# A change to a kernel

A Trainium2 kernel in raw Bass. Each change is traced through the code before it is run; then its result is given, and at the end why.

## The inputs

From the reference program:

~~~python
kernel_name = 'mk_decoder_preln_d4_seqx_r4_ed7d3e'
~~~

The reference program's inputs, by name, type and shape:

~~~text
x: float32 [16, 128, 256]
ctx_1024: float32 [16, 128, 256]
mask_BxS2_bf1: bool [16, 128]
L0_attn_Wq: float32 [768, 256]
L0_attn_bq: float32 [768]
L0_attn_gq: float32 [16]
L0_attn_bq_ln: float32 [16]
L0_attn_keys: float32 [32, 64, 16]
L0_attn_values: float32 [32, 64, 32]
L0_attn_Wres: float32 [32, 16]
L0_attn_bres: float32 [32]
L0_attn_Wmem: float32 [64, 32]
L0_attn_bmem: float32 [64]
L0_attn_Wo: float32 [256, 1024]
L0_attn_g_out: float32 [256]
L0_attn_b_out: float32 [256]
L0_xattn_Wk: float32 [256, 256]
L0_xattn_Wv: float32 [256, 256]
L0_xattn_bv: float32 [256]
L0_xattn_Wq: float32 [256, 256]
L0_xattn_bq: float32 [256]
L0_xattn_Wo: float32 [256, 256]
L0_xattn_bo: float32 [256]
L0_ffn_router_weight: float32 [32, 256]
L0_ffn_router_bias: float32 [32]
L0_ffn_gate_w: float32 [32, 128, 256]
L0_ffn_up_w: float32 [32, 128, 256]
L0_ffn_down_w: float32 [32, 256, 128]
L0_ffn_shared_gate_w: float32 [256, 256]
L0_ffn_shared_up_w: float32 [256, 256]
L0_ffn_shared_down_w: float32 [256, 256]
L1_attn_W_in: float32 [256, 1024]
L1_attn_conv_w: float32 [512, 1, 4]
L1_attn_conv_b: float32 [512]
L1_attn_W_xproj: float32 [512, 33]
L1_attn_W_dt: float32 [1, 512]
L1_attn_b_dt: float32 [512]
L1_attn_A_log: float32 [512, 16]
L1_attn_D: float32 [512]
L1_attn_W_out: float32 [512, 256]
L1_attn_norm_w: float32 [256]
L1_xattn_gm: float32 [256]
L1_xattn_bm: float32 [256]
L1_xattn_gl: float32 [256]
L1_xattn_bl: float32 [256]
L1_xattn_Wq: float32 [256, 1024]
L1_xattn_Wk: float32 [256, 1024]
L1_xattn_Wv: float32 [256, 1024]
L1_xattn_Wo: float32 [1024, 256]
L1_ffn_kernel: bfloat16 [256, 256]
L1_ffn_input_scale: float32 [1]
L1_ffn_kernel_scale: float32 [1]
L1_ffn_bias: bfloat16 [256]
L2_attn_Wq: float32 [256, 256]
L2_attn_Wk: float32 [256, 256]
L2_attn_Wv: float32 [256, 256]
L2_xattn_Wq: float32 [256, 256]
L2_xattn_bq: float32 [256]
L2_xattn_Wk: float32 [256, 256]
L2_xattn_bk: float32 [256]
L2_xattn_Wv: float32 [256, 256]
L2_xattn_bv: float32 [256]
L2_xattn_Wo: float32 [256, 256]
L2_xattn_bo: float32 [256]
L2_ffn_gate_W: float32 [256, 8]
L2_ffn_gate_b: float32 [8]
L2_ffn_W1: float32 [8, 256, 1024]
L2_ffn_b1: float32 [8, 1024]
L2_ffn_W2: float32 [8, 1024, 256]
L2_ffn_b2: float32 [8, 256]
L3_attn_w_in: float32 [256, 256]
L3_attn_b_in: float32 [256]
L3_attn_conv_w: float32 [256, 256, 3]
L3_attn_conv_b: float32 [256]
L3_attn_A_log: float32 [256, 16]
L3_attn_D: float32 [256]
L3_attn_w_B: float32 [16, 256]
L3_attn_b_B: float32 [16]
L3_attn_w_C: float32 [16, 256]
L3_attn_b_C: float32 [16]
L3_attn_w_d1: float32 [16, 256]
L3_attn_b_d1: float32 [16]
L3_attn_w_d2: float32 [256, 16]
L3_attn_b_d2: float32 [256]
L3_attn_w_out: float32 [256, 256]
L3_attn_b_out: float32 [256]
L3_xattn_Wq: float32 [256, 256]
L3_xattn_bq: float32 [256]
L3_xattn_Wkv: float32 [256, 512]
L3_xattn_bkv: float32 [512]
L3_xattn_Wproj: float32 [256, 256]
L3_xattn_bproj: float32 [256]
L3_ffn_wi: float32 [1024, 256]
L3_ffn_bi: float32 [1024]
L3_ffn_wo: float32 [256, 1024]
L3_ffn_bo: float32 [256]
L3_ffn_lora_A: float32 [8, 16, 256]
L3_ffn_lora_B: float32 [8, 1024, 16]
L3_ffn_gate_w: float32 [8, 256]
L3_ffn_gate_b: float32 [8]
~~~

## The kernel

This version passes the check below. Parts that the changes do not touch are left out, as marked.

~~~python
from contextlib import ExitStack
import numpy as np
import concourse.bass as bass
from concourse import mybir
F32 = mybir.dt.float32
BF16 = mybir.dt.bfloat16
FP8 = mybir.dt.float8e4
U32 = mybir.dt.uint32
U8 = mybir.dt.uint8
ALU = mybir.AluOpType
ACT = mybir.ActivationFunctionType
AX = mybir.AxisListType
P = 128
# ... lines 14 to 18 left out
GT = GROUP * P
BANK = 512
# ... lines 21 to 23 left out
class Signal:
    def __init__(self, totals, sem, num, per):
        self.totals, self.sem, self.num, self.per, self.base = totals, sem, num, per, totals.get(num, 0)
    def up(self, by=1):
        self.totals[self.num] = self.totals.get(self.num, 0) + by
        return self.sem, by
    def at(self, turn, part=None):
        return self.sem, self.base + turn * self.per + (self.per if part is None else part + 1)
class Fills:
    def __init__(self, s, name, banks, by):
        self.banks, self.by = banks, by
        self.full = s.flag(name + "_full")
        self.gone = {e: s.flag(f"{name}_emptied_{e}") for e in sorted(set(by))}
    def bank(self, n):
        return self.banks[n % len(self.banks)]
    def filled(self, n):
        return self.full.at(n)
    def done(self, n):
        return self.gone[self.by[n % len(self.by)]].up()
    def emptied(self, n):
        e = self.by[n % len(self.by)]
        rounds, left = divmod(n, len(self.by))
        return self.gone[e].at(rounds * self.by.count(e) + self.by[:left + 1].count(e) - 1)
    def before(self, n):
        return [self.emptied(n - len(self.banks))] if n >= len(self.banks) else []
class Planned(Fills):
    def __init__(self, s, name, banks, plan):
        super().__init__(s, name, banks, [e for _, e in plan])
        self.number = {what: n for n, (what, _) in enumerate(plan)}
    def __getitem__(self, what):
        return self.number[what]
class Core:
    def __init__(self, nc, ctx, W):
        self.nc, self.ctx, self.W = nc, ctx, W
        self.twins = [ctx.enter_context(nc.psum_tensor(f"bank{n}", [P, 2, BANK], F32)) for n in range(4)]
        self.banks = [twin[:, n, :] for twin in self.twins for n in range(2)]
# ... lines 60 to 71 left out
        at = self.low
# ... lines 73 to 84 left out
        self.tiles, self.loads = {}, 0
# ... lines 86 to 88 left out
        at = self.c.low if self.side == "low" else self.c.high - self.size
# ... lines 90 to 108 left out
class Stage:
    def __init__(self, c, name, low=0, high=0):
        self.c, self.name = c, name
        self.at, self.end = c.low + low, c.high - high
        self.sems = []
    def sb(self, name, shape, dt=F32):
        at = self.at
# ... lines 116 to 118 left out
    def flag(self, name, per=1):
# ... lines 120 to 122 left out
        return Signal(self.c.totals, sem, num, per)
# ... lines 124 to 139 left out
        self.sums, self.moments = s.flag(name + "_sums"), s.flag(name + "_moments")
# ... lines 141 to 180 left out
def one_head(c, s, w, name, cross):
# ... lines 182 to 186 left out
    qT, kT = [s.sb(f"qT{n}", [P, KC, GT]) for n in range(2)], [s.sb(f"kT{n}", [P, KC, GT]) for n in range(2)]
    v = [s.sb(f"v{n}", [P, GROUP, D]) for n in range(2)]
    prob, pT, oT = s.sb("prob", [P, GROUP, P]), s.sb("pT", [P, GROUP, P]), s.sb("oT", [P, KC, GT])
# ... lines 190 to 192 left out
    front = Fills(s, "front", c.banks[0:4], "av")
# ... lines 194 to 198 left out
    flat = lambda t: t[:, :, :].rearrange("p b k -> p (b k)")
    row = lambda n: X[:, n, :]
# ... lines 201 to 299 left out
    def scalar(what, g):
# ... lines 301 to 311 left out
        elif what in ("qk0", "qk1"):
# ... lines 313 to 315 left out
            if cross:
                act.activation(qT[g % 2][:, m, :], front.bank(n)[:, :], ACT.Identity, bias=bqs[:, m:m + 1], scale=D ** -0.5).then_inc(*front.done(n))
            else:
                act.activation(qT[g % 2][:, m, :], front.bank(n)[:, :], ACT.Copy, scale=D ** -0.5).then_inc(*front.done(n))
# ... lines 320 to 332 left out
        elif what == "flip" and not cross:
# ... lines 334 to 337 left out
            act.copy(flat(pT), late.bank(n)[:, :]).then_inc(*late.done(n))
# ... lines 339 to 342 left out
    def vector(what, g):
# ... lines 344 to 386 left out
        elif what == "flip" and cross:
# ... lines 388 to 391 left out
            dve.tensor_copy(flat(pT), late.bank(n)[:, :]).then_inc(*late.done(n))
# ... lines 393 to 436 left out
def many_heads(c, s, w, name, heads=16, hd=16):
# ... lines 438 to 444 left out
    one = s.sb("one", [P, 2, 2 * hd])
    prob = [[s.sb(f"prob{n}{j}", [P, 4, P]) for j in range(4)] for n in range(2)]
    pT = [[s.sb(f"pT{n}{j}", [P, 4, P]) for j in range(4)] for n in range(2)]
# ... lines 448 to 452 left out
    row = lambda n: X[:, n, :]
# ... lines 454 to 481 left out
    score = [Fills(s, f"score{j}", [c.banks[j]], "a") for j in range(4)]
    flip = Fills(s, "flip", c.banks[4:6], "av")
    mix = Fills(s, "mix", c.banks[6:7], "v")
    def tensor(what, n):
# ... lines 486 to 523 left out
        elif what == "score":
# ... lines 525 to 529 left out
            for j in range(4):
                for gone in score[j].before(n):
                    pe.wait_ge(*gone)
            for m in range(KC):
                for parity in range(2):
                    for j in range(4):
                        at, strip = 2 * m + parity, slice(32 * j, 32 * j + 32)
                        t = pe.matmul(score[j].bank(n)[:, at * P:(at + 1) * P], q[g % 2][parity][strip, m, cols], kT[g % 2][strip, m, cols],
                                      start=True, stop=True)
                        if at == 3:
                            t.then_inc(*score[j].full.up())
        elif what == "flip":
# ... lines 542 to 544 left out
            pe.wait_ge(*score[j].emptied(u))
# ... lines 546 to 548 left out
        elif what == "mix":
# ... lines 550 to 552 left out
            if b == 0:
                pe.wait_ge(*side.emptied(side["value", 2 * g]))
                pe.wait_ge(*side.emptied(side["value", 2 * g + 1]))
# ... lines 556 to 559 left out
            for m in range(KC):
                for total in range(2):
                    cols = slice((2 * total + m) * P, (2 * total + m + 1) * P)
                    for parity in range(2):
                        for j in range(4):
                            weight = one[:, parity, :] if total else v[g % 2][:, b, 8 * m + 2 * j + parity, :]
                            t = pe.matmul(mix.bank(n)[32 * j:32 * j + 32, cols], weight, pT[n % 2][j][:, 2 * m + parity, :],
# ... lines 567 to 576 left out
    def empty_turn(engine, copy, n):
        g, k = divmod(n, 4)
        at = side["turn", n]
        if g:
            engine.wait_ge(*side.filled(side["value", 2 * g - 1]))
        engine.wait_ge(*side.filled(at))
        copy((xT if k < KC else cT)[:, k % KC, :], side.bank(at)[:, :]).then_inc(*side.done(at))
    def empty_value(engine, copy, n):
        g, half = divmod(n, 2)
        at = side["value", n]
        engine.wait_ge(*side.filled(at))
        made = side.bank(at)[:, :].rearrange("p (b h r e) -> p b h r e", b=2, r=2, e=hd)
        to = v[g % 2][:, 2 * half:2 * half + 2, :, :].rearrange("p b (h r) e -> p b h r e", r=2)
        for b in range(2):
            for parity in range(2):
                t = copy(to[:, b, :, parity, parity * hd:parity * hd + hd], made[:, b, :, parity, :])
        t.then_inc(*side.done(at))
    def empty_flip(engine, copy, n):
# ... lines 595 to 598 left out
        copy(pT[u % 2][j][:, :, :].rearrange("p i k -> p (i k)"), flip.bank(n)[:, :]).then_inc(*flip.done(n))
    def scalar(what, n):
# ... lines 601 to 604 left out
        elif what == "q":
# ... lines 606 to 608 left out
            for parity in range(2):
                t = act.activation(q[g % 2][parity][:, m, :], side.bank(at)[:, :], ACT.Identity, bias=bq[:, parity, m:m + 1], scale=mask[:, parity:parity + 1])
            t.then_inc(*side.done(at))
        elif what == "value" and n % 2 == 0:
            empty_value(act, act.copy, n)
        elif what == "soft":
            for j in range(4):
# ... lines 616 to 618 left out
                for i in range(4):
                    t = act.activation(prob[n % 2][j][:, i, :], score[j].bank(n)[:, i * P:(i + 1) * P], ACT.Exp, bias=top[:, j, i:i + 1])
                t.then_inc(*score[j].done(n))
        elif what == "flip" and n % 2 == 0:
            empty_flip(act, act.copy, n)
    def vector(what, n):
        if what == "begin":
# ... lines 626 to 632 left out
            for parity in range(2):
                dve.memset(one[:, parity, parity * hd:(parity + 1) * hd], 1.0)
            t = dve.tensor_scalar(mask[:, :], mask[:, :], hd ** -0.5, None, ALU.mult)
# ... lines 636 to 655 left out
        elif what == "value" and n % 2:
            empty_value(dve, dve.tensor_copy, n)
        elif what == "soft":
            for j in range(4):
                dve.wait_ge(*score[j].filled(n))
                dve.tensor_reduce(top[:, j, :], score[j].bank(n)[:, :].rearrange("p (i k) -> p i k", i=4), AX.X, ALU.max, negate=True).then_inc(*topped.up())
# ... lines 662 to 690 left out
def perceiver(c, s, w, name, heads=16, hd=64):
    nc, X = c.nc, c.X
    pe, act, dve, pool = nc.tensor, nc.scalar, nc.vector, nc.gpsimd
    HB, UNITS = 8, 4 * NSEQ
# ... lines 695 to 700 left out
    qT, kT = [s.sb(f"qT{n}", [P, HB, P]) for n in range(2)], [s.sb(f"kT{n}", [P, HB, 2 * P]) for n in range(2)]
    v = [s.sb(f"v{n}", [P, 2, heads * hd]) for n in range(2)]
    masked, prob = [s.sb(f"masked{n}", [P, 4, 2 * P]) for n in range(2)], [s.sb(f"prob{n}", [P, 4, 2 * P]) for n in range(3)]
    low, total, inv = s.sb("low", [P, 2, 4]), s.sb("total", [P, 3, 4]), s.sb("inv", [P, 3, 4])
    pT = [s.sb(f"pT{n}", [P, 2, 2, P]) for n in range(4)]
# ... lines 706 to 710 left out
    row = lambda n: X[:, n, :]
    def order():
# ... lines 713 to 721 left out
        for i in range(UNITS + 4):
# ... lines 723 to 730 left out
            if i < UNITS:
                yield "score", i
# ... lines 733 to 748 left out
    side = Planned(s, "side", c.banks[7:8], [(step, emptier[step[0]][step[1] % len(emptier[step[0]])]) for step in order() if step[0] in emptier])
    score = [Fills(s, f"score{j}", c.banks[2 * j:2 * j + 2], "v") for j in range(2)]
    flip = Fills(s, "flip", c.banks[4:6], "av")
    def tensor(what, n):
# ... lines 753 to 791 left out
        elif what == "v":
            a, part = divmod(n, 4)
            half, cols = part // 2, slice(part % 2 * BANK, (part % 2 + 1) * BANK)
# ... lines 795 to 800 left out
        elif what == "score":
# ... lines 802 to 805 left out
            for j in range(2):
                for gone in score[j].before(n):
                    pe.wait_ge(*gone)
            for i in range(2):
                m = 2 * part + i
                for j in range(2):
                    strip = slice(j * hd, (j + 1) * hd)
                    t = pe.matmul(score[j].bank(n)[:, i * 2 * P:(i + 1) * 2 * P], qT[a % 2][strip, m, :], kT[a % 2][strip, m, :], start=True, stop=True)
                    if i == 1:
                        t.then_inc(*score[j].full.up())
# ... lines 816 to 824 left out
        elif what == "mix":
# ... lines 826 to 833 left out
            for i in range(2):
                m, cols = 2 * part + i, slice((2 * (part % 2) + i) * P, (2 * (part % 2) + i + 1) * P)
                for half in range(2):
                    for j in range(2):
                        h = 2 * m + j
                        t = pe.matmul(c.banks[6][j * hd:(j + 1) * hd, cols], v[a % 2][:, half, h * hd:(h + 1) * hd], pT[(2 * n + i) % 4][:, half, j, :],
# ... lines 840 to 851 left out
        at = side["k", n]
# ... lines 853 to 856 left out
        at = side["v", n]
# ... lines 858 to 861 left out
    def empty_flip(engine, copy, n):
# ... lines 863 to 865 left out
        copy(pT[n % 4][:, :, :, :].rearrange("p a j k -> p (a j k)"), flip.bank(n)[:, :]).then_inc(*flip.done(n))
    def scalar(what, n):
        if what == "begin":
            act.wait_ge(*w.ready)
        elif what == "turn":
            at = side[what, n]
            act.wait_ge(*side.filled(at))
            for k in range(KC):
                for part in range(2):
                    t = act.activation(kvT[n % 2][:, k, part * P:(part + 1) * P], side.bank(at)[:, (2 * k + part) * P:(2 * k + part + 1) * P], ACT.Identity,
                                       bias=w["affine"][:, 2 * part + 1, k:k + 1], scale=w["affine"][:, 2 * part, k:k + 1])
            t.then_inc(*side.done(at))
        elif what == "q":
# ... lines 879 to 881 left out
            act.activation(qT[a % 2][:, 4 * half:4 * half + 4, :].rearrange("p m t -> p (m t)"), side.bank(at)[:, :], ACT.Copy,
                           scale=-hd ** -0.5).then_inc(*side.done(at))
# ... lines 884 to 887 left out
        elif what == "soft":
            for j in range(2):
                if n >= 3 and j == 0:
                    act.wait_ge(*flip.filled(2 * (n - 3) + 1))
                act.wait_ge(*score[j].emptied(n))
                for i in range(2):
                    h = 2 * i + j
                    t = act.activation(prob[n % 3][:, h, :], masked[n % 2][:, h, :], ACT.Exp, bias=low[:, n % 2, h:h + 1], scale=-1.0,
# ... lines 896 to 899 left out
        elif what == "mix" and n % 2:
# ... lines 901 to 904 left out
            act.copy(oT[a % 2][:, 4 * pair:4 * pair + 4, :].rearrange("p m t -> p (m t)"), c.banks[6][:, :]).then_inc(*unmixed.up())
    def vector(what, n):
        if what == "begin":
            dve.wait_ge(*w.ready)
            flat = hide[:, :, :].rearrange("p b k -> p (b k)")
            dve.tensor_copy(flat, w["keep"][:, :]).then_inc(*hid.up())
# ... lines 911 to 913 left out
            dve.tensor_scalar(flat, flat, 0.0, 1e30, ALU.is_equal, ALU.mult).then_inc(*begun.up())
# ... lines 915 to 938 left out
        elif what == "soft":
            if n % 4 == 0:
                dve.wait_ge(*side.emptied(side["hide", n // 4]))
            for j in range(2):
                if n >= 2 and j == 0:
                    dve.wait_ge(*softened.at(n - 2))
                dve.wait_ge(*score[j].filled(n))
                for i in range(2):
                    h = 2 * i + j
                    t = dve.tensor_tensor_reduce(masked[n % 2][:, h, :], score[j].bank(n)[:, i * 2 * P:(i + 1) * 2 * P], hidden[n // 4 % 2][:, :], 1.0, 3e38,
                                                 ALU.add, ALU.min, low[:, n % 2, h:h + 1])
                t.then_inc(*score[j].done(n))
# ... lines 951 to 977 left out
class Scan:
    def __init__(self, c, s, w, name, units, banks, ybanks, drive):
# ... lines 980 to 984 left out
        self.spread = Fills(s, "spread", banks, "va")
# ... lines 986 to 1036 left out
    def scalar(self, what, N, dt, A, ready):
        act, n = self.c.nc.scalar, N % 16
        if what == "spread":
# ... lines 1040 to 1043 left out
            for m in range(2):
                t = act.activation(self.decay[N % 2][:, m, :], dt[:, m, :], ACT.Exp, scale=A[:, m, n:n + 1])
# ... lines 1046 to 1050 left out
    def vector(self, what, N, dtx, ready):
# ... lines 1052 to 1060 left out
        elif what == "scan":
            flat = lambda t: t[:, :, :].rearrange("p m t -> p (m t)")
# ... lines 1063 to 1066 left out
            dve.tensor_tensor_scan(flat(self.state[N % 3]), flat(self.decay[N % 2]), flat(self.drive), 0.0, ALU.mult, ALU.add).then_inc(*self.scanned.up())
# ... lines 1068 to 1079 left out
def mamba(c, s, w, name, taps=4):
# ... lines 1081 to 1091 left out
    scan = Scan(c, s, w, name, 2 * NGROUP, c.banks[4:6], c.banks[0:2], c.twins[1])
# ... lines 1093 to 1097 left out
    row = lambda n: X[:, n, :]
# ... lines 1099 to 1117 left out
    side = Planned(s, "side", c.banks[6:8], [(step, emptier[step[0]]) for step in order() if step[0] in emptier])
# ... lines 1119 to 1165 left out
    def scalar(what, n):
# ... lines 1167 to 1170 left out
        elif what == "apply":
            act.wait_ge(*norm.normed.at(n))
            for b in range(GROUP):
                t = act.activation(row(GROUP * n + b), row(GROUP * n + b), ACT.Identity, bias=back[:, b:b + 1], scale=grow[:, b:b + 1])
            t.then_inc(*moved.up())
        elif what == "turn":
# ... lines 1177 to 1181 left out
            act.activation(xT[:, k, :], side.bank(at)[:, :], ACT.Copy, scale=w["norm_w"][:, k:k + 1]).then_inc(*side.done(at))
# ... lines 1183 to 1196 left out
        elif what == "silu":
            act.wait_ge(*convolved.at(4 * n + 3))
            act.wait_ge(*side.emptied(side["gate", 4 * n + 3]))
            flat = lambda t: t[:, :, :].rearrange("p m t -> p (m t)")
            act.activation(flat(xc[n % 2]), flat(xc[n % 2]), ACT.Silu).then_inc(*silued.up())
            act.activation(flat(z[n % 2]), flat(z[n % 2]), ACT.Silu).then_inc(*shaped.up())
            act.preload_act_table_set(EXP_AND_LN)
        elif what == "delta":
            at = side[what, n]
            act.wait_ge(*side.filled(at))
            for half in range(2):
                if n >= 2 and half == 0:
                    act.wait_ge(*scan.scanned.at(16 * (2 * (n - 2) + 1) + 15))
                for m in range(2 * half, 2 * half + 2):
                    scale, bias = w["w_dt"][:, m:m + 1], w["cols"][:, m, taps + 1:taps + 2]
                    act.activation(dt[n % 2][:, m, :], side.bank(at)[:, :], ACT.Relu, bias=bias, scale=scale)
                    t = act.activation(soft[:, m, :], side.bank(at)[:, :], ACT.Abs, bias=bias, scale=scale)
                t.then_inc(*softened.up()) if half == 0 else t.then_inc(*side.done(at))
        elif what == "step":
            g, half = divmod(n, 2)
            flat = halves(soft, half).rearrange("p m t -> p (m t)")
            act.wait_ge(*side.emptied(side["delta", g]))
            act.activation(flat, flat, ACT.Exp, scale=-1.0).then_inc(*stepped.up())
            act.wait_ge(*stepped.at(n))
            act.activation(flat, flat, ACT.Ln, bias=1.0).then_inc(*placed.up())
# ... lines 1222 to 1325 left out
def sequence_ssm(c, s, w, name, taps=3, rank=16):
# ... lines 1327 to 1339 left out
    scan = Scan(c, s, w, name, NGROUP, c.banks[4:6], c.banks[0:2], c.twins[1])
# ... lines 1341 to 1344 left out
    sums, moments, cshift, croot, cback = s.flag("csums"), s.flag("cmoments"), s.flag("cshift"), s.flag("croot"), s.flag("cback")
    finished, shaped = s.flag("finished"), s.flag("shaped")
    row = lambda n: X[:, n, :]
    by_sequence = lambda t: t.rearrange("p (b t) -> p b t", b=GROUP)
    flat = lambda t: t[:, :, :].rearrange("p m t -> p (m t)")
# ... lines 1350 to 1365 left out
    side = Planned(s, "side", c.banks[6:8], [(step, emptier[step[0]]) for step in order() if step[0] in emptier])
# ... lines 1367 to 1427 left out
    def scalar(what, n):
# ... lines 1429 to 1432 left out
        elif what == "apply":
            act.wait_ge(*norm.normed.at(n))
            for b in range(GROUP):
                t = act.activation(row(GROUP * n + b), row(GROUP * n + b), ACT.Identity, bias=back[:, b:b + 1], scale=grow[:, b:b + 1])
# ... lines 1437 to 1444 left out
        elif what == "silu":
            if n >= 2:
                act.wait_ge(*side.filled(side["out", 2 * (n - 2) + 1]))
            for m in range(KC):
                at = side["conv", 2 * n + m]
                act.wait_ge(*cback.at(2 * n + m))
                for b in range(GROUP):
                    cut = slice(b * P, (b + 1) * P)
                    t = act.activation(h[n % 2][:, m, cut], side.bank(at)[:, cut], ACT.Silu, bias=cmr[m][:, b:b + 1], scale=crs[m][:, b:b + 1])
# ... lines 1454 to 1459 left out
        elif what == "delta":
# ... lines 1461 to 1465 left out
            act.activation(dt[g % 2][:, m, :], side.bank(at)[:, :], ACT.Relu, bias=w["cols"][:, m, 2:3])
            act.activation(soft[:, m, :], side.bank(at)[:, :], ACT.Abs, bias=w["cols"][:, m, 2:3]).then_inc(*side.done(at))
        elif what == "step":
            act.wait_ge(*side.emptied(side["delta", 2 * n + 1]))
            act.activation(flat(soft), flat(soft), ACT.Exp, scale=-1.0).then_inc(*stepped.up())
            act.wait_ge(*stepped.at(n))
            act.activation(flat(soft), flat(soft), ACT.Ln, bias=1.0).then_inc(*placed.up())
# ... lines 1473 to 1628 left out
def lora(c, s, w, name, experts=8, ff=1024, rank=16):
# ... lines 1630 to 1642 left out
    row = lambda n: X[:, n, :]
# ... lines 1644 to 1667 left out
    side = Planned(s, "side", c.banks[4:6], [(step, emptier[step[0]][step[1] % len(emptier[step[0]])]) for step in order() if step[0] in emptier])
    base, change = Fills(s, "base", c.banks[0:2], "a"), Fills(s, "change", c.banks[2:4], "v")
    out = Fills(s, "out", c.banks[6:8], "v")
    def tensor(what, n):
# ... lines 1672 to 1697 left out
        elif what == "up":
            g, m = divmod(n, FC)
            cols = slice(m * P, (m + 1) * P)
# ... lines 1701 to 1721 left out
        at = side["turn", n]
# ... lines 1723 to 1726 left out
    def scalar(what, n):
# ... lines 1728 to 1734 left out
        elif what == "up":
# ... lines 1736 to 1742 left out
            act.activation(h1[:, m, :], base.bank(n)[:, :], ACT.Relu, bias=w["bi"][:, m:m + 1]).then_inc(*base.done(n))
# ... lines 1744 to 1844 left out
def fp8_linear(c, s, w, name):
# ... lines 1846 to 1859 left out
    turn, out = Fills(s, "turn", c.banks[0:4], "a"), Fills(s, "out", c.banks[4:8], "a")
    row = lambda n: X[:, n, :]
# ... lines 1862 to 1905 left out
    def scalar(what, n):
        if what == "begin":
            act.wait_ge(*begun.at(1))
        elif what == "quantize":
            size, scale, value = quantized_from(n)
# ... lines 1911 to 1914 left out
            act.activation(pick[:, 0:size], value, ACT.Abs, scale=scale).then_inc(*sized.up())
# ... lines 1916 to 1927 left out
        elif what == "out":
# ... lines 1929 to 1932 left out
            act.activation(yb[g % 2][:, b, :], out.bank(n)[:, 0:D], ACT.Copy, scale=prod[:, 0:1]).then_inc(*out.done(n))
    def vector(what, n):
# ... lines 1935 to 1947 left out
        elif what == "quantize":
            size, scale, value = quantized_from(n)
# ... lines 1950 to 1955 left out
            dve.tensor_scalar(small8[n % 2][:, 0:size], value, scale, None, ALU.mult, saturate=False).then_inc(*cast.up())
            dve.tensor_scalar(big8[:, 0:size], value, scale, 0.5, ALU.mult, ALU.mult, saturate=False).then_inc(*spilled.up())
# ... lines 1958 to 1980 left out
class Lists:
    def __init__(self, c, s, w, side, hot, one, experts, picks, tiles):
        self.c, self.w, self.side, self.hot, self.one = c, w, side, hot, one
        self.experts, self.picks, self.tiles = experts, picks, tiles
        E, cols = experts, NSEQ * picks
        self.held, self.full = s.sb("held", [P, NSEQ + 1, E]), s.sb("full", [P, E, NSEQ])
        self.counts, self.first, self.row0 = s.sb("counts", [P, E]), s.sb("first", [P, E + 1]), s.sb("row0", [P, E])
        self.slot, self.at, self.pos, self.tile = s.sb("slot", [P, NSEQ, E]), s.sb("at", [P, cols]), s.sb("pos", [P, cols]), s.sb("tile", [P, cols])
        self.marks, self.lane, self.token = s.sb("marks", [P, tiles]), s.sb("lane", [P, 1]), s.sb("token", [P, NSEQ])
        self.spot, self.mine = [s.sb(f"spot{n}", [P, P]) for n in range(4)], [s.sb(f"mine{n}", [P, picks, tiles]) for n in range(4)]
# ... lines 1991 to 1994 left out
    def order(self):
# ... lines 1996 to 1998 left out
        for b in range(NSEQ):
            yield "mine", b
# ... lines 2001 to 2020 left out
    def tensor(self, what, n):
# ... lines 2022 to 2036 left out
        elif what == "list":
# ... lines 2038 to 2042 left out
            for j in range(self.picks):
# ... lines 2044 to 2046 left out
                t = pe.matmul(side.bank(at)[:, 0:self.tiles], self.spot[col % 4][:, :], self.mine[n % 4][:, j, :], start=col == 0, stop=last)
                t.then_inc(*(side.full if last else self.listing).up())
    def vector(self, what, n):
# ... lines 2050 to 2088 left out
        elif what == "mine":
# ... lines 2090 to 2092 left out
            dve.tensor_tensor(self.mine[n % 4][:, :, :], self.marks[:, :].unsqueeze(1).broadcast_to(wide),
# ... lines 2094 to 2108 left out
def memory_attention(c, s, w, name, slots=48, kdim=16, nkeys=64, hd=64, chunks=6, per=8, pairs=4):
    nc, X = c.nc, c.X
    pe, act, dve, pool = nc.tensor, nc.scalar, nc.vector, nc.gpsimd
    UNITS, RING = chunks * NSEQ, 6
    norm, last = Norm(c, s, "norm", rows=1), Norm(c, s, "last", rows=1)
    kn, kbd, vw = s.sb("kn", [P, 16]), s.sb("kbd", [P, pairs, pairs * P]), s.sb("vw", [P, 16, P])
    wr, wr1, brow = s.sb("wr", [P, per, hd]), s.sb("wr1", [P, hd]), s.sb("brow", [P, 2, hd])
    mean, bmean, eights, least = s.sb("mean", [P, KC, slots]), s.sb("bmean", [P, slots]), s.sb("eights", [P, hd]), s.sb("least", [P, 1])
    xh, xT = [s.sb(f"xh{n}", [P, D]) for n in range(3)], s.sb("xT", [P, KC, P])
    q, sq, qv = s.sb("q", [P, slots, kdim]), s.sb("sq", [P, slots, kdim]), s.sb("qv", [P, slots])
    qT = [s.sb(f"qT{n}", [P, chunks, P]) for n in range(2)]
    t = [s.sb(f"t{n}", [P, 2, per, nkeys]) for n in range(RING)]
    top, low = [s.sb(f"top{n}", [P, per, 8]) for n in range(2)], [s.sb(f"low{n}", [P, per, 8]) for n in range(2)]
    tot, base = [s.sb(f"tot{n}", [P, per]) for n in range(2)], [s.sb(f"base{n}", [P, per]) for n in range(2)]
    pT, neg = [s.sb(f"pT{n}", [P, pairs, P]) for n in range(2)], [s.sb(f"neg{n}", [P, BANK]) for n in range(2)]
    fk, fq = [s.sb(f"fk{n}", [P, 8, P]) for n in range(2)], [s.sb(f"fq{n}", [P, 8, P]) for n in range(2)]
    fv, sm = [s.sb(f"fv{n}", [P, 2 * per, hd]) for n in range(2)], [[s.sb(f"sm{j}{n}", [P, 4, P]) for n in range(2)] for j in range(2)]
# ... lines 2126 to 2129 left out
    negated, kept, inverted = (s.flag(k) for k in ("negated", "kept", "inverted"))
    centred, stored = s.flag("centred"), s.flag("stored", 3)
    row = lambda n: X[:, n, :]
    flat = lambda a: a.rearrange("p s k -> p (s k)")
    feature = lambda n: (n // chunks) * 4 + (0, 1, None, None, 2, 3)[n % chunks]
    value = lambda n: n % chunks in (2, 3)
    def order():
        def front(a):
            return [("norm", a), ("stats", a + 1), ("xturn", a), ("query", 2 * a), ("query", 2 * a + 1), ("square", a), ("scale", a), ("qturn", 2 * a), ("qturn", 2 * a + 1)]
# ... lines 2139 to 2145 left out
        yield "res", 0
# ... lines 2147 to 2150 left out
        yield "score", 0
        for n in range(UNITS + 4):
            if n % chunks == 0 and n // chunks + 1 < NSEQ:
                ahead = front(n // chunks + 1)
            if n + 1 < UNITS:
# ... lines 2156 to 2158 left out
                yield "score", n + 1
# ... lines 2160 to 2169 left out
            if ahead:
                yield ahead.pop(0)
            if n < UNITS:
                yield "spare", n
            if behind:
                yield behind.pop(0)
            if 0 <= n - 4 < UNITS:
                yield "recall", n - 4
                if (n - 4) % chunks == chunks - 1:
                    yield from behind
                    behind = attend((n - 4) // chunks)
            if ahead:
                yield ahead.pop(0)
            if n < UNITS:
                yield "total", n
# ... lines 2185 to 2192 stand in the diff
                     "pair": [(("pair", 2 * n + j), "v") for j in range(2)], "mix": [(("num", n), "v"), (("den", n), "a")], "out": [(("out", n), "v")]}.get(what, [])
    side = Planned(s, "side", c.banks[6:8], attended)
    def tensor(what, n):
        if (what, n) in front.number:
            at = front[what, n]
            for gone in front.before(at):
                pe.wait_ge(*gone)
        if (what, n) in side.number and what != "pair":
            to = side[what, n]
            for gone in side.before(to):
                pe.wait_ge(*gone)
        if what == "begin":
            pe.wait_ge(*w.ready)
        elif what == "keys":
            pe.wait_ge(*keyed.at(0))
            for j in range(pairs):
                m = pe.transpose(side.bank(to)[:, j * P:(j + 1) * P], w["keys"][:, n * pairs + j, :], c.ident[:, :])
            m.then_inc(*side.full.up())
        elif what == "vals":
            for j in range(pairs):
                m = pe.matmul(side.bank(to)[:, j * P:(j + 1) * P], w["vals"][:, n * pairs + j, :], w["wmem2"][:, :], start=True, stop=True)
            m.then_inc(*side.full.up())
        elif what in ("res", "bres"):
            pe.matmul(side.bank(to)[:, 0:hd], w["wres" if what == "res" else "bres"][:, :], w["wmem"][:, :], start=True, stop=True).then_inc(*side.full.up())
        elif what == "xturn":
# ... lines 2218 to 2221 left out
        elif what == "query":
# ... lines 2223 to 2226 left out
            pe.wait_ge(*front.emptied(front["xturn", a]))
            for k in range(KC):
                m = pe.matmul(front.bank(at)[:, 0:hi - lo], xT[:, k, :], w["wq"][:, k, lo:hi], start=k == 0, stop=k == KC - 1)
            m.then_inc(*front.full.up())
        elif what == "qturn":
            a, half = divmod(n, 2)
            pe.wait_ge(*scaled.at(a))
            for i, ch in enumerate(range(4) if half == 0 else (4, 5)):
                m = pe.transpose(front.bank(at)[:, i * P:(i + 1) * P], flat(q[:, :, :])[:, ch * P:(ch + 1) * P], c.ident[:, :])
            m.then_inc(*front.full.up())
        elif what == "score":
            a, ch = divmod(n, chunks)
            if n == 0:
                pe.wait_ge(*side.emptied(side["keys", 3]))
# ... lines 2241 to 2247 stand in the diff
            pe.wait_ge(*picked.at(n))
            for j in range(pairs):
                m = pe.transpose(turn.bank(n)[:, j * P:(j + 1) * P], flat(t[n % RING][:, 0, :, :])[:, j * P:(j + 1) * P], c.ident[:, :])
            m.then_inc(*turn.full.up())
        elif what == "recall":
            a, ch = divmod(n, chunks)
            if n == 0:
                pe.wait_ge(*side.emptied(side["vals", 3]))
# ... lines 2256 to 2269 stand in the diff
            pe.wait_ge(*kept.at(4 * a + 3))
            for j in range(2):
                for gone in side.before(side["pair", 2 * n + j]):
                    pe.wait_ge(*gone)
            for i in range(4):
                for j in range(2):
                    rows = slice(hd * j, hd * j + hd)
                    m = pe.matmul(side.bank(side["pair", 2 * n + j])[:, i * P:(i + 1) * P], fk[a % 2][rows, 4 * half + i, :], fq[a % 2][rows, 4 * half + i, :],
                                  start=True, stop=True)
                    if i == 3:
                        m.then_inc(*side.full.up())
        elif what == "mix":
            a, half = divmod(n, 2)
            pe.wait_ge(*recall.emptied(chunks * a + 3))
            if n == 0:
                pe.wait_ge(*begun.at(0, 6))
            for part in ("num", "den"):
# ... lines 2287 to 2291 left out
                for i in range(4):
                    for j in range(2):
                        weight = fv[a % 2][:, 8 * half + 2 * i + j, :] if part == "num" else eights[:, :]
                        m = pe.matmul(side.bank(to)[hd * j:hd * j + hd, i * P:(i + 1) * P], weight, sm[j][half][:, i, :], start=True, stop=True)
# ... lines 2296 to 2302 left out
    def scalar(what, n):
# ... lines 2304 to 2308 left out
        elif what == "keys":
            to = side["keys", n]
            act.wait_ge(*side.filled(to))
            act.copy(kbd[:, n, :], side.bank(to)[:, :]).then_inc(*side.done(to))
        elif what == "xturn":
            at = front[what, n]
            if n:
                act.wait_ge(*front.filled(front["query", 2 * n - 1]))
            act.wait_ge(*front.filled(at))
            act.copy(xT[:, :, :].rearrange("p k t -> p (k t)"), front.bank(at)[:, 0:D]).then_inc(*front.done(at))
        elif what == "square":
            act.wait_ge(*front.emptied(front["query", 2 * n + 1]))
            act.activation(flat(sq[:, :, :]), flat(q[:, :, :]), ACT.Square).then_inc(*squared.up())
        elif what == "scale":
            act.wait_ge(*summed.at(n))
            act.activation(qv[:, :], qv[:, :], ACT.Ln).then_inc(*rooted.up())
            act.wait_ge(*rooted.at(n, 0))
            act.activation(qv[:, :], qv[:, :], ACT.Exp, scale=-0.5).then_inc(*rooted.up())
        elif what == "qturn":
            a, half = divmod(n, 2)
            at = front[what, n]
            lo, hi = (0, 4) if half == 0 else (4, 6)
            if a >= 2:
                act.wait_ge(*recall.filled(chunks * (a - 2) + hi - 1))
            act.wait_ge(*front.filled(at))
            act.activation(qT[a % 2][:, lo:hi, :].rearrange("p c t -> p (c t)"), front.bank(at)[:, 0:(hi - lo) * P], ACT.Identity, bias=w["gb"][:, 1:2],
                           scale=w["gb"][:, 0:1]).then_inc(*front.done(at))
        elif what == "score":
            if n >= RING:
                act.wait_ge(*turn.filled(n - RING))
# ... lines 2339 to 2345 stand in the diff
            act.activation(both, both, ACT.Exp).then_inc(*exped.up())
        elif what == "top":
            act.wait_ge(*lowered.at(n))
            act.activation(flat(low[n % 2][:, :, :]), flat(low[n % 2][:, :, :]), ACT.Exp).then_inc(*raised.up())
        elif what == "total":
            act.wait_ge(*totalled.at(n))
            act.activation(tot[n % 2][:, :], tot[n % 2][:, :], ACT.Ln).then_inc(*logged.up())
        elif what == "turn":
            if n >= 2:
                act.wait_ge(*recall.filled(n - 2))
            act.wait_ge(*turn.filled(n))
            act.copy(pT[n % 2][:, :, :].rearrange("p j t -> p (j t)"), turn.bank(n)[:, :]).then_inc(*turn.done(n))
        elif what == "recall":
            a, ch = divmod(n, chunks)
            if value(n):
# ... lines 2361 to 2377 stand in the diff
            to = side["den", n]
            if n >= 2:
                act.wait_ge(*side.emptied(side["num", n - 2]))
            elif n == 0:
                act.wait_ge(*begun.at(0, 6))
            act.wait_ge(*side.filled(to))
            act.activation(den[n % 2][:, :], side.bank(to)[:, :], ACT.Ln, bias=least[:, 0:1]).then_inc(*side.done(to))
            act.wait_ge(*side.emptied(to))
            act.activation(den[n % 2][:, :], den[n % 2][:, :], ACT.Exp, scale=-1.0).then_inc(*inverted.up())
    def vector(what, n):
        if what == "begin":
            dve.wait_ge(*w.ready)
            for k in range(KC):
                m = dve.tensor_reduce(mean[:, k, :], w["wq"][:, k, :].rearrange("p (s e) -> p s e", e=kdim), AX.X, ALU.add)
# ... lines 2392 to 2411 left out
            dve.memset(eights[:, :], hd ** 0.5)
            dve.memset(least[:, :], hd ** 0.5 * 1e-5).then_inc(*begun.up())
# ... lines 2414 to 2416 left out
        elif what == "res":
            to = side["res", 0]
            dve.wait_ge(*side.filled(to))
            dve.tensor_copy(wr1[:, :], side.bank(to)[:, 0:hd]).then_inc(*side.done(to))
            dve.wait_ge(*side.emptied(to))
            dve.tensor_tensor(wr[:, :, :], wr1[:, :].unsqueeze(1).broadcast_to([P, per, hd]), w["own"][:, :].unsqueeze(2).broadcast_to([P, per, hd]), ALU.mult).then_inc(*centred.up())
        elif what == "bres":
# ... lines 2424 to 2426 left out
            for j in range(2):
                rows = slice(hd * j, hd * j + hd)
                m = dve.tensor_tensor(brow[rows, j, :], side.bank(to)[rows, 0:hd], w["bmem_row"][rows, :], ALU.add)
            m.then_inc(*side.done(to))
            dve.wait_ge(*side.emptied(to))
        elif what == "vals":
# ... lines 2433 to 2436 left out
            dve.tensor_tensor(vw[:, pairs * n:pairs * n + pairs, :], side.bank(to)[:, :].rearrange("p (j d) -> p j d", j=pairs),
                              brow[:, :, :].rearrange("p j d -> p (j d)").unsqueeze(1).broadcast_to([P, pairs, P]), ALU.add).then_inc(*side.done(to))
# ... lines 2439 to 2444 left out
        elif what == "query":
# ... lines 2446 to 2448 left out
            if n and half == 0:
                dve.wait_ge(*front.filled(front["qturn", 2 * a - 1]))
            dve.wait_ge(*front.filled(at))
            dve.tensor_tensor(flat(q[:, lo:hi, :]), front.bank(at)[:, 0:(hi - lo) * kdim], w["bq"][:, lo * kdim:hi * kdim], ALU.add).then_inc(*front.done(at))
# ... lines 2453 to 2459 left out
        elif what == "scale":
            dve.wait_ge(*rooted.at(n))
            dve.tensor_tensor(q[:, :, :], q[:, :, :], qv[:, :].unsqueeze(2).broadcast_to([P, slots, kdim]), ALU.mult).then_inc(*scaled.up())
        elif what == "top":
# ... lines 2464 to 2467 left out
            dve.wait_ge(*score.emptied(n))
            for i in range(per):
# ... lines 2470 to 2474 left out
            dve.tensor_tensor(low[n % 2][:, :, :], top[n % 2][:, :, :], top[n % 2][:, :, 0:1].broadcast_to([P, per, 8]), ALU.subtract).then_inc(*lowered.up())
# ... lines 2476 to 2480 left out
        elif what == "spare":
            dve.wait_ge(*topped.at(n))
            for i in range(per):
# ... lines 2484 to 2516 left out
    def gpsimd(what, n):
# ... lines 2518 to 2522 left out
        elif what == "base":
# ... lines 2524 to 2526 left out
            pool.tensor_tensor(both, both, base[n % 2][:, :].unsqueeze(1).unsqueeze(3).broadcast_to([P, 2, per, nkeys]), ALU.subtract).then_inc(*shifted.up())
        elif what == "exp":
            pool.wait_ge(*exped.at(n))
            mine = flat(t[n % RING][:, 0, :, :])
            pool.tensor_tensor(mine, mine, flat(t[n % RING][:, 1, :, :]), ALU.subtract).then_inc(*picked.up())
        elif what == "recall" and not value(n):
            a, ch = divmod(n, chunks)
            f = feature(n)
            to = (fk if ch < 2 else fq)[a % 2][:, ch % 4 * pairs:ch % 4 * pairs + pairs, :].rearrange("p j t -> p (j t)")
            pool.wait_ge(*recall.emptied(n))
            pool.wait_ge(*positive.at(f))
            pool.tensor_tensor(to, to, neg[f % 2][:, :], ALU.add).then_inc(*kept.up())
# ... lines 2539 to 2552 left out
def top1(c, s, w, name, experts=8, ff=1024, tiles=24):
    nc, X, W = c.nc, c.X, c.W
    pe, act, dve, pool, sp = nc.tensor, nc.scalar, nc.vector, nc.gpsimd, nc.sync
    FC, RING, E = ff // P, 8, experts
# ... lines 2557 to 2562 left out
    hot, one, hotT = s.sb("hot", [P, NSEQ, E]), s.sb("one", [P, NSEQ, 1, E]), s.sb("hotT", [E, GT])
# ... lines 2564 to 2571 left out
    row = lambda n: X[:, n, :]
# ... lines 2573 to 2614 left out
        order_of_fills += [("up", 2 * n - 2), ("up", 2 * n - 1)] if 1 <= n <= tiles else []
        order_of_fills += [("turn_h", 2 * n - 4), ("turn_h", 2 * n - 3)] if 2 <= n <= tiles + 1 else []
        order_of_fills += [("down", n - 3)] if 3 <= n else []
    side = Planned(s, "side", c.banks, list(fills()))
    lists = Lists(c, s, w, side, hot, one, E, 1, tiles)
    def tensor(what, n):
# ... lines 2621 to 2644 left out
        elif what == "owe":
            g, half = divmod(n, 2)
            pe.wait_ge(*side.emptied(side["flip", g]))
            for b in range(2):
                cols = slice((2 * half + b) * P, (2 * half + b + 1) * P)
# ... lines 2650 to 2720 left out
    def vector(what, n):
        at = side.number.get((what, n))
# ... lines 2723 to 2772 left out
        elif what in ("slots", "owner", "mine", "spot", "tokens"):
# ... lines 2774 to 2848 left out
def top4(c, s, w, name, experts=32, groups=4, picks=4, tiles=96):
    nc, X = c.nc, c.X
    pe, act, dve, pool, sp = nc.tensor, nc.scalar, nc.vector, nc.gpsimd, nc.sync
    E, RING, PAIRS, per = experts, 8, tiles // 2, experts // groups
# ... lines 2853 to 2861 left out
    hot, one = s.sb("hot", [P, NSEQ, E]), s.sb("one", [P, NSEQ, picks, E])
# ... lines 2863 to 2869 left out
    row = lambda n: X[:, n, :]
# ... lines 2871 to 2908 left out
    plan = []
    for g in range(NGROUP):
        plan += [(("turn", 2 * g), "a"), (("turn", 2 * g + 1), "v"), (("gate", g), "a")]
        for j in (2 * g, 2 * g + 1):
            plan += [(("shared_gate", j), "a"), (("shared_up", j), "v")]
        plan += [(("shared_down", 2 * g), "v"), (("shared_down", 2 * g + 1), "v")]
    plan += [(("total", 0), "v"), (("rank", 0), "v"), (("owner", 0), "v"), (("list", 0), "v")]
    for n in range(PAIRS + 3):
        plan += [(("turn_x", n), "v")] if n < PAIRS else []
        plan += [(("up", n - 1), "v")] if 1 <= n <= PAIRS else []
        plan += [(("turn_h", n - 2), "a")] if 2 <= n <= PAIRS + 1 else []
        plan += [(("down", n - 3), "av"[n % 2])] if 3 <= n else []
    side = Planned(s, "side", c.banks, plan)
    lists = Lists(c, s, w, side, hot, one, E, picks, tiles)
    def tensor(what, n):
# ... lines 2924 to 2950 left out
        elif what == "shared_down":
# ... lines 2952 to 2954 left out
            for b in range(2):
                cols = slice((2 * half + b) * P, (2 * half + b + 1) * P)
# ... lines 2957 to 2992 left out
        at = side["turn", n]
# ... lines 2994 to 2998 left out
        at = side["down", n]
# ... lines 3000 to 3004 left out
        at = side.number.get((what, n))
# ... lines 3006 to 3031 left out
    def choose(g):
        lane, mine = w["iota"][:, 0:groups].unsqueeze(1).broadcast_to(wide), slice(GROUP * g, GROUP * g + GROUP)
# ... lines 3034 to 3036 left out
        for b in range(GROUP):
            for n in range(groups):
                t = dve.max(top[:, b, n, :], sfc[:, b, n * per:(n + 1) * per])
# ... lines 3040 to 3059 left out
        dve.tensor_tensor(view, view, gsel[:, :, :].unsqueeze(3).broadcast_to([P, GROUP, groups, per]), ALU.mult).then_inc(*routed.up())
# ... lines 3061 to 3071 left out
        dve.tensor_tensor(one[:, mine, :, :], w["iota"][:, 0:E].unsqueeze(1).unsqueeze(1).broadcast_to(wider),
                          atf[:, :, 0:picks].unsqueeze(3).broadcast_to(wider), ALU.is_equal).then_inc(*routed.up())
        dve.wait_ge(*routed.at(g, 12))
        dve.tensor_tensor(sel[:, :, :, :], one[:, mine, :, :], sc[:, :, :].unsqueeze(2).broadcast_to(wider), ALU.mult).then_inc(*routed.up())
        dve.tensor_reduce(hot[:, mine, :], one[:, mine, :, :].rearrange("p b j e -> p b e j"), AX.X, ALU.add).then_inc(*signed.up())
# ... lines 3077 to 3088 left out
    def vector(what, n):
        at = side.number.get((what, n))
# ... lines 3091 to 3119 left out
        elif what in ("slots", "owner", "mine", "spot", "tokens"):
# ... lines 3121 to 3209 left out
        for engine in (nc.tensor, nc.vector, nc.scalar, nc.gpsimd):
# ... lines 3211 to 3358 left out
def kernel(**inputs):
# ... lines 3360 to 3363 left out
    for name, value in laid_out(inputs).items():
        arrays["in_" + name] = np.ascontiguousarray(value)
# ... lines 3366 to 3369 left out
~~~

## The check

Each version is built for the chip and then run in the instruction-level simulator with its race detector on. The run must end, and the outputs must be finite and agree with the reference within bounds. A version can fail by a data race, a semaphore race, a deadlock, NaN or inf, wrong values, a read of memory that it has not written, or a refusal by the build. The simulator fills memory that was never written with NaN and refuses most reads of bytes that still belong to an earlier tile.

## Change 1, to the kernel above

~~~diff
--- before.py
+++ after.py
@@ -2185,8 +2185,9 @@
         yield from behind
     def plan(of):
         return [((what, n), of[what][n % len(of[what])]) for what, n in order() if what in of]
-    front = Planned(s, "front", c.banks[5:6], plan({"xturn": "a", "query": "v", "qturn": "a"}))
-    score, turn, recall = Fills(s, "score", c.banks[0:2], "a"), Fills(s, "turn", c.banks[2:3], "a"), Fills(s, "recall", c.banks[3:5], "a")
+    front = Planned(s, "front", c.banks[3:4], plan({"xturn": "a", "query": "v", "qturn": "a"}))
+    by_bank = lambda a: a.rearrange("p (j x) -> p j x", j=2)
+    score, turn, recall = Fills(s, "score", [c.twins[0][:, :, 0:2 * P]], "a"), Fills(s, "turn", c.banks[2:3], "a"), Fills(s, "recall", [c.twins[2][:, :, 0:2 * P]], "a")
     attended = []
     for what, n in order():
         attended += {"keys": [(("keys", n), "a")], "vals": [(("vals", n), "v")], "res": [(("res", n), "v")], "bres": [(("bres", n), "v")],
@@ -2241,7 +2242,10 @@
             for gone in score.before(n):
                 pe.wait_ge(*gone)
             pe.wait_ge(*front.emptied(front["qturn", 2 * a + ch // 4]))
-            pe.matmul(score.bank(n)[:, :], qT[a % 2][:, ch, :], kbd[:, ch % pairs, :], start=True, stop=True).then_inc(*score.full.up())
+            for j in range(2):
+                strip = slice(hd * j, hd * j + hd)
+                m = pe.matmul(score.bank(n)[:, j, :], qT[a % 2][strip, ch, :], kbd[strip, ch % pairs, j * 2 * P:(j + 1) * 2 * P], start=True, stop=True)
+            m.then_inc(*score.full.up())
         elif what == "turn":
             for gone in turn.before(n):
                 pe.wait_ge(*gone)
@@ -2256,14 +2260,20 @@
             for gone in recall.before(n):
                 pe.wait_ge(*gone)
             pe.wait_ge(*turn.emptied(n))
-            for j in range(pairs):
-                out, res, known = recall.bank(n)[:, j * P:(j + 1) * P], wr[:, 2 * j:2 * j + 2, :].rearrange("p s d -> p (s d)"), vw[:, ch % pairs * pairs + j, :]
-                if value(n):
-                    pe.matmul(out, qT[a % 2][:, ch, :], res, start=True, stop=False)
-                    m = pe.matmul(out, pT[n % 2][:, j, :], known, start=False, stop=True)
-                else:
-                    pe.matmul(out, res, qT[a % 2][:, ch, :], start=True, stop=False)
-                    m = pe.matmul(out, known, pT[n % 2][:, j, :], start=False, stop=True)
+            for i in range(2):
+                for j in (i, i + 2):
+                    strip = slice(j // 2 * hd, j // 2 * hd + hd)
+                    out, res, mine = recall.bank(n)[:, j // 2, i * P:(i + 1) * P], wr[strip, 2 * j:2 * j + 2, :].rearrange("p s d -> p (s d)"), qT[a % 2][strip, ch, :]
+                    if value(n):
+                        pe.matmul(out, mine, res, start=True, stop=False)
+                    else:
+                        pe.matmul(out, res, mine, start=True, stop=False)
+                for j in (i, i + 2):
+                    out, known = recall.bank(n)[:, j // 2, i * P:(i + 1) * P], vw[:, ch % pairs * pairs + j, :]
+                    if value(n):
+                        m = pe.matmul(out, pT[n % 2][:, j, :], known, start=False, stop=True)
+                    else:
+                        m = pe.matmul(out, known, pT[n % 2][:, j, :], start=False, stop=True)
             m.then_inc(*recall.full.up())
         elif what == "pair":
             a, half = divmod(n, 2)
@@ -2339,7 +2349,7 @@
             elif n < 2:
                 act.wait_ge(*keyed.at(0))
             act.wait_ge(*score.filled(n))
-            act.copy(flat(t[n % RING][:, 0, :, :]), score.bank(n)[:, :]).then_inc(*score.done(n))
+            act.copy(by_bank(flat(t[n % RING][:, 0, :, :])), score.bank(n)[:, :, :]).then_inc(*score.done(n))
         elif what == "exp":
             both = t[n % RING][:, :, :, :].rearrange("p a s k -> p (a s k)")
             act.wait_ge(*shifted.at(n))
@@ -2361,17 +2371,17 @@
                 if ch == 2 and a >= 2:
                     act.wait_ge(*side.filled(side["num", 2 * (a - 2) + 1]))
                 act.wait_ge(*recall.filled(n))
-                act.copy(flat(fv[a % 2][:, per * (ch - 2):per * (ch - 1), :]), recall.bank(n)[:, :]).then_inc(*recall.done(n))
+                act.copy(by_bank(flat(fv[a % 2][:, per * (ch - 2):per * (ch - 1), :])), recall.bank(n)[:, :, :]).then_inc(*recall.done(n))
             else:
                 f = feature(n)
                 to = (fk if ch < 2 else fq)[a % 2][:, ch % 4 * pairs:ch % 4 * pairs + pairs, :].rearrange("p j t -> p (j t)")
                 if f >= 2:
                     act.wait_ge(*kept.at(f - 2))
                 act.wait_ge(*recall.filled(n))
-                act.activation(neg[f % 2][:, :], recall.bank(n)[:, :], ACT.Relu, scale=-1.0).then_inc(*negated.up())
+                act.activation(by_bank(neg[f % 2][:, :]), recall.bank(n)[:, :, :], ACT.Relu, scale=-1.0).then_inc(*negated.up())
                 if ch == 0 and a >= 2:
                     act.wait_ge(*side.filled(side["pair", 4 * (a - 2) + 3]))
-                act.activation(to, recall.bank(n)[:, :], ACT.Relu).then_inc(*recall.done(n))
+                act.activation(by_bank(to), recall.bank(n)[:, :, :], ACT.Relu).then_inc(*recall.done(n))
                 act.wait_ge(*negated.at(f))
                 act.activation(neg[f % 2][:, :], neg[f % 2][:, :], ACT.Exp, scale=-1.0).then_inc(*positive.up())
         elif what == "mix":
~~~

### Trace

1. Hunks in diff order.
 - Plan hunk: `front` moves from bank 5 to bank 3. `score` becomes one slot, `twins[0][:, :, 0:256]`, the first halves of banks 0 and 1. `recall` becomes one slot over the first halves of banks 4 and 5. `by_bank` is new, and `turn` keeps bank 2.
 - PE `score`: one K=128, N=512 matmul becomes two K=64, N=256 matmuls, with one increment on the last.
 - PE `recall`: the residual matmuls contract 64 rows and the `known` ones stay at 128. The order is i, then j in (i, i+2).
 - ACT `score`: the copy into `t` uses 3-D views.
 - ACT `recall`: the value copy and the two Relu reads use 3-D views.

2. Bank map. `self.twins` holds four [P, 2, 512] fp32 tensors, so twin 0 is banks 0-1, twin 1 is 2-3, twin 2 is 4-5 and twin 3 is 6-7. The new use is score {0,1}, turn {2}, front {3}, recall {4,5}, `side = Planned(s, "side", c.banks[6:8], attended)` {6,7}. No bank has two owners. `front` had one bank before too, so its `before(n)` still gives `emptied(n - 1)`. Does anything cross from the preceding stage into bank 3? The stage hand-over is in omitted lines; nothing printed singles out bank 3.

3. Score slot counts. `len(self.banks)` is 1, so `before(0)` is empty, `before(1)` is `emptied(0)` and `before(47)` is `emptied(46)`. With `by` = "a", `emptied(n)` computes `rounds = n`, `left = 0`, giving `at(n)`, base + n + 1. ACT makes one `score.done` per score, so the value is reached exactly when copy n completes. If NSEQ were 8, UNITS would be 48 and the last trip behaves like the middle one.

4. Does one slot make a cycle for score? PE `score` n+1 waits for ACT `score` n. The order yields `"score", 0` ahead of the loop and `"score", n + 1` in trip n, so ACT copy n precedes score n+1. That copy waits on `score.filled(n)`, PE's preceding score, and for n >= 8 on `turn.filled(n - 8)`, an older turn. Every edge points backward in the common order, so no cycle arises from these.

5. Does one slot make a cycle for recall? PE `recall` n now waits on `emptied(n - 1)`. ACT `recall` n-1 waits on `recall.filled(n - 1)`, on `kept.at(f - 2)` and at ch 0 or 2 on a `pair` or `num` fill two sequences back. For n = 6 (a = 1, ch = 0) the wait is on recall 5, f = 3, needing `kept.at(1)`, produced by Pool at recall 1. Pool there waits on `recall.emptied(1)` and `positive.at(1)`, both older. For a = 2, ch = 0 the wait is `pair` 3, fed by attend(0), which `yield from behind` flushes no later than the end of the following sequence, before recall of sequence 2 begins. All of these edges also point backward.

6. Score arithmetic. Chunk ch holds 8 slots of 16 dims on partitions, since `qturn` transposes `flat(q)[:, ch*P:(ch+1)*P]`. Slots 0-3 are rows 0-63 and slots 4-7 are rows 64-127. The columns of `kbd` are 8 slots x 64 keys, so slots 0-3 own columns 0-255. The new operands are rows 0-63 with columns 0:256, and rows 64-127 with columns 256:512. This equals the old product if off-slot blocks are zero. The layout of `w["keys"]` is in omitted lines; the name `kbd`, and one full-width product that gives per-slot scores from a stacked q, require exactly that block form: otherwise the passing kernel would mix slots. Bias rows in `qT` multiply zeros in the dropped part, so nothing is lost.

7. Residual arithmetic. `wr[p, s, :] = wr1[p, :] * own[p, s]`, and `own` selects the slot of row p by the same argument. Pair j covers slots 2j and 2j+1, rows 32j to 32j+31. Strip j//2 gives: j=0, rows 0-31 inside 0-63; j=1, rows 32-63 inside 0-63; j=2, rows 64-95 inside 64-127; j=3, rows 96-127 inside 64-127. Each strip contains the nonzero rows. `known` still contracts all 128 rows of `pT`, which hold 2 slots x 64 keys.

8. Output placement. j=0 goes to twin half 0, columns 0-127; j=1 to half 0, 128-255; j=2 to half 1, 0-127; j=3 to half 1, 128-255. `by_bank` splits 512 into 2 x 256, and j*128 equals (j//2)*256 + (j%2)*128, so the reader sees the old order. Score places column block j in half j, the same map. The bytes ACT reads in each bank, 0:256, are all written, so no unwritten half is read.

9. Accumulation bits. Trainium skill (PSUM) says a `first_mm` clears the whole bank's bits over the written quadrants, and that two groups open at once in the same bank and quadrant cannot both use `first_mm`. For i=0: start into bank 4, start into bank 5, add into bank 4, add into bank 5. Then i=1 starts in bank 4 while the i=0 group there is complete; only bits are cleared, and columns 0-127 keep their data. At any time each bank has one open group. The adds hit columns with bits set by the residual over all 128 output partitions.

10. Row tiles. The PSUM page of the Trainium skill warns that TensorE writes from different row tiles into one bank collide. Score: rows 0-63 write bank 0, rows 64-127 write bank 1. Recall residuals: rows 0-63 only bank 4, rows 64-127 only bank 5. Is a residual of i=1 concurrent with the full-array `known` into the same bank? The full-array matmul occupies those row groups too, so it is not a disjoint row tile beside the strip; the strip's rows follow it. No disjoint pair shares a bank.

11. Completion. One increment sits on the last matmul of each fill while an earlier one writes the other bank. The TensorE page of the Trainium skill says matmuls start and end in program order, also across row tiles, so the last increment covers both banks and the `qT`, `wr`, `kbd` reads.

12. Reader release for recall. For the chunks that are not value chunks, ACT reads banks 4-5 twice, first into `neg` with `negated.up()`, then into `to` with `recall.done(n)`. PE now reuses the slot one recall later, behind the second read's increment. Could the first read be outstanding? The ScalarE queue is strict FIFO by the TensorE and PSUM pages, and both reads stream from the same banks in that order; the second cannot finish ahead of the first. The score copy is a single read. Pool touches only `neg` and `to` in SBUF.

13. Legality. Partition starts 0 and 64 with 64 rows match on both operands; outputs are 256 or 128 fp32 inside one bank. ACT takes [P, 2, 256] from PSUM with a bank step of 512, and output views have the same shape; reading several banks in one instruction is allowed on trn2 (advanced page). `flat(...)` outputs are contiguous 512 runs, so the split is valid. Slicing `score.bank(n)[:, j, :]` has three dimensions as built. Locals `strip`, `mine`, `out` and `res` are assigned before use in the same branch.

14. Initial data. `kbd` is still guarded by `side.emptied(side["keys", 3])` and `vw` by `side.emptied(side["vals", 3])`. DVE writes `wr` in the `res` step; the wait set is untouched and `wr` is read over fewer rows. No new byte is read.

15. Weighing. No fault found. The riskiest access is the mixed 64-row and 128-row accumulation in banks 4 and 5; it closes on `recall.bank(n)[:, j // 2, i * P:(i + 1) * P]`, which ties each row strip to its own bank. Residual doubt lies in the omitted weight layouts and any omitted 2-D reader. The forecast is a pass.

Verdict before the run: it passes the check (chance of passing: 90 in 100).

### Result

The version passed the check.

## Why change 1 passed

A near version failed with a data race:

~~~text
PsumBankConflict: PSUM bank conflict (core 0): PE WRITE(bank2) and the earlier PE WRITE(bank2) both use PSUM bank 4, partitions 0-31, and nothing orders them: the earlier instruction is PE instruction #79 and engine PE is only synchronized with PE instructions through #70. PSUM collision: two Tensor Engine matmuls from different row tiles (stationary operands at SBUF partitions 0 and 32, tiling mode 32x128) write the same PSUM bank quadrant (partitions 0-127 and 0-127) without ordering. The PE array runs different row tiles of one tiling mode concurrently; on trn2 this is NRT error 1004 (PSUM_COLLISION) at 4 or more fp32 columns per matmul and silently wrong sums at 1-2 columns.
[cut]
~~~

From that version to this one:

~~~diff
--- before.py
+++ after.py
@@ -2263,5 +2263,5 @@
             for i in range(2):
                 for j in (i, i + 2):
-                    strip = slice(32 * j, 32 * j + 32)
+                    strip = slice(j // 2 * hd, j // 2 * hd + hd)
                     out, res, mine = recall.bank(n)[:, j // 2, i * P:(i + 1) * P], wr[strip, 2 * j:2 * j + 2, :].rearrange("p s d -> p (s d)"), qT[a % 2][strip, ch, :]
                     if value(n):
~~~

The rule comes from the skill's PSUM page and the message: different row tiles of one tiling mode must not write one bank concurrently. The easiest break is in PE `recall`, where residuals j = 0 and j = 1 both write bank 4, and j = 2 and j = 3 both write bank 5. `strip = slice(j // 2 * hd, j // 2 * hd + hd)` gives rows 0-63 for j = 0, 1 and rows 64-127 for j = 2, 3. With `recall.bank(n)[:, j // 2, i * P:(i + 1) * P]`, each bank receives one 64-row tile only.

The near version used `slice(32 * j, 32 * j + 32)`. Then j = 0 starts at partition 0 and j = 1 at partition 32, both writing bank 4 in mode 32x128. That matches the message's bank and partitions; the likely pair is the i = 0 and i = 1 residuals of bank 4. The full-height `known` matmuls between them in program order did not satisfy the checker.

The wider strip does not change the sums if `wr` is zero outside its slots' rows, as the passing values support. Score is safe in the same way: rows 0-63 write bank 0, rows 64-127 write bank 1.

On a chip. No chip run of this version is shown, and a pass in the simulator leaves that open.

The trace in hindsight. The forecast was right. Step 10 decided it: each 64-row strip has its own bank. Its argument that the full-array matmul means "the strip's rows follow it" lacks support as an ordering: in the near version such matmuls stood between the two residuals and the pair was still reported. Step 4 is false: "for n >= 8 on `turn.filled(n - 8)`"; `RING` is 6, so the wait starts at n = 6 on `turn.filled(n - 6)`. It still points backward. Steps 6 and 7 inferred the zero blocks of `kbd` and `own` from left-out layouts, step 3 supposed NSEQ = 8, and step 5 leaned on the left-out body of `attend`. The pass settles the layouts and the absence of a deadlock in simulation.

To carry over. When a matmul's contraction is cut into row strips, list the strip's start partition, tiling mode and output bank for every matmul, and check that no bank gets two row tiles of one mode without ordering between them. Do not count full-height matmuls issued in between as ordering two different row tiles.
